# A change to a kernel

A Trainium2 kernel in raw Bass. Each change is traced through the code before it is run; then its result is given, and at the end why.

## The inputs

From the reference program:

~~~python
kernel_name = 'mk_conv_attn_hybrid_d4_conv_nchw512_r4_3b1ea1'
~~~

The reference program's inputs, by name, type and shape:

~~~text
x: float32 [256, 128, 7, 7]
L0_conv_gamma: float32 [128]
L0_conv_beta: float32 [128]
L0_conv_w_qkv: float32 [128, 384]
L0_conv_rel_table: float32 [13, 13, 8]
L0_conv_w_out: float32 [128, 128]
L0_conv_b_out: float32 [128]
L1_conv_gn_scale: float32 [128]
L1_conv_gn_bias: float32 [128]
L1_conv_wq: float32 [128, 128]
L1_conv_bq: float32 [128]
L1_conv_wk: float32 [128, 128]
L1_conv_bk: float32 [128]
L1_conv_wv: float32 [128, 128]
L1_conv_bv: float32 [128]
L1_conv_wp: float32 [128, 128]
L1_conv_bp: float32 [128]
L2_ffn_Wg: float32 [128, 8]
L2_ffn_bg: float32 [8]
L2_ffn_W1: float32 [8, 128, 192]
L2_ffn_b1: float32 [8, 192]
L2_ffn_W2: float32 [8, 192, 128]
L2_ffn_b2: float32 [8, 128]
L3_attn_Wq: float32 [128, 128]
L3_attn_bq: float32 [128]
L3_attn_Wk: float32 [128, 128]
L3_attn_bk: float32 [128]
L3_attn_Wv: float32 [128, 128]
L3_attn_bv: float32 [128]
L3_ffn_Wr: float32 [8, 128]
L3_ffn_br: float32 [8]
L3_ffn_W1: float32 [8, 128, 512]
L3_ffn_b1: float32 [8, 512]
L3_ffn_W2: float32 [8, 512, 128]
L3_ffn_b2: float32 [8, 128]
~~~

## The kernel

This version passes the check below. Parts that the changes do not touch are left out, as marked.

~~~python
from contextlib import ExitStack
import concourse.bass as bass
from concourse import mybir
F32 = mybir.dt.float32
F32R = mybir.dt.float32r
U32 = mybir.dt.uint32
ALU = mybir.AluOpType
ACT = mybir.ActivationFunctionType
AX_X = mybir.AxisListType.X
C = 128
N = 49
IMAGES = 256
GI = 8
T = GI * N
NG = IMAGES // GI
PAIRS = GI // 2
# ... lines 17 to 20 left out
B1 = 64
R = B1 + N
# ... lines 23 to 25 left out
def due(count):
    assert isinstance(count, int) or count.min_val > 0, "a wait that could be for nothing"
    return not isinstance(count, int) or count > 0
def over_groups(eng, body, head=2, tail=2):
    for g in range(head):
        body(g, g % 2)
    with eng.Fori(head // 2, (NG - tail) // 2) as i:
        for j in range(2):
            body(i * 2 + j, j)
    for g in range(NG - tail, NG):
        body(g, g % 2)
def exists(g):
    return not isinstance(g, int) or g < NG
def cols(g):
    return bass.ds(g * T, T) if not isinstance(g, int) else slice(g * T, g * T + T)
# ... lines 41 to 43 left out
    def __init__(self, nc, prefix):
        self.nc, self.prefix, self.held = nc, prefix, []
# ... lines 46 to 60 left out
        def _(sp):
            for dst, src in loads:
                sp.dma_start(dst, src).then_inc(loaded, 16)
            sp.wait_ge(loaded, 16 * len(loads))
def heads_phase(nc, sh, a, kind, x_in):
# ... lines 66 to 69 left out
    SW = HEADS * sum(widths)
    NS = len(scales)
    X, ident, mean_w = sh.X, sh.ident, sh.mean_w
    with ExitStack() as ctx:
        def sb(name, shape, dt=F32):
            return ctx.enter_context(nc.sbuf_tensor(f"{kind}_{name}", shape, dt))
        sem = ctx.enter_context(PhaseSemaphores(nc, kind))
        pj = [ctx.enter_context(nc.psum_tensor(f"{kind}_pj{i}", [C, 512], F32)) for i in range(2)]
        vps = ctx.enter_context(nc.psum_tensor(f"{kind}_vps", [C, 4, C], F32))
        sps = [ctx.enter_context(nc.psum_tensor(f"{kind}_sps{i}", [C, 512], F32)) for i in range(2)]
        ptps = ctx.enter_context(nc.psum_tensor(f"{kind}_ptps", [C, 512], F32))
        ops_ = [ctx.enter_context(nc.psum_tensor(f"{kind}_ops{i}", [C, 512], F32)) for i in range(2)]
# ... lines 82 to 85 left out
        cen = [sb(f"cen{i}", [C, T]) for i in range(2)]
        sq = sb("sq", [C, T])
        rs = sb("rs", [C, T])
        xn = [sb(f"xn{i}", [C, T]) for i in range(2)]
        twice = sb("twice", [C, GI, 2, N])
        qt = [sb(f"qt{i}", [C, T]) for i in range(2)]
        kt = sb("kt", [C, T])
        kbd = [sb(f"kbd{i}", [C, GI, HEADS, N]) for i in range(2)]
        vbd = [sb(f"vbd{i}", [S2, GI, C]) for i in range(2)]
        sc = [sb(f"sc{i}", [R, SW]) for i in range(2)]
        pr = [sb(f"pr{i}", [R, SW]) for i in range(4)]
        mx = [sb(f"mx{i}", [R, NS * HEADS]) for i in range(2)]
        sm = [sb(f"sm{i}", [R, NS * HEADS]) for i in range(2)]
        rc = [sb(f"rc{i}", [R, NS * HEADS]) for i in range(2)]
        pt = [sb(f"pt{i}", [S2, HP * R]) for i in range(2)]
        ot = sb("ot", [C, T])
# ... lines 102 to 109 left out
        wloaded, wready, bmm = sem("weights_loaded"), sem("weights_ready"), sem("bias_products")
        x_loaded = [sem(f"x_loaded{i}") for i in range(2)]
        mean_done, cen_done, sq_done, var_done = sem("mean"), sem("centred"), sem("squared"), sem("variance")
        ln_done, rs_done, xn_done, pos_done = sem("logvar"), sem("rstd"), sem("normed"), sem("positioned")
        q_mm, k_mm, q_done, k_done, kbd_done = sem("q_mm"), sem("k_mm"), sem("q_out"), sem("k_out"), sem("kbd")
        v_mm, v_done, twice_done = sem("v_mm"), sem("v_out"), sem("twice")
        s_mm, add_done, max_done, sub_done, exp_done = sem("s_mm"), sem("biased"), sem("maxed"), sem("shifted"), sem("exped")
        sum_done, rec_done, prob_done, merged = sem("summed"), sem("recip"), sem("probs"), sem("merged")
        t_mm, t_done, pv_mm, o_done, out_mm, res_done = sem("t_mm"), sem("t_out"), sem("pv_mm"), sem("o_out"), sem("out_mm"), sem("residual")
# ... lines 119 to 121 left out
        block = ctx.enter_context(nc.Block())
# ... lines 123 to 152 left out
            def mean(g, j):
                if not exists(g):
                    return
                landed(pe, g, j)
                if due(g):
                    pe.wait_ge(q_done, g)
                pe.matmul(pj[0][:, 0:T], mean_w[:, :], X[:, cols(g)], start=True, stop=True).then_inc(mean_done, 1)
            def var(g, j):
                if not exists(g):
                    return
                pe.wait_ge(sq_done, g + 1)
                pe.wait_ge(cen_done, g + 1)
                pe.matmul(pj[0][:, 0:T], mean_w[:, :], sq[:, :], start=True, stop=True).then_inc(var_done, 1)
# ... lines 166 to 222 left out
            def out(g):
                if not window or (isinstance(g, int) and g < 0):
                    return
                pe.wait_ge(o_done, g + 1)
                pe.wait_ge(k_done, g + 3 if exists(g + 2) else NG)
                if due(g):
                    pe.wait_ge(res_done, g)
                pe.matmul(pj[1][:, 0:T], wo[:, :], ot[:, :], start=True, stop=True).then_inc(out_mm, 1)
# ... lines 231 to 269 left out
        def _(dve):
# ... lines 271 to 377 left out
            def body(g, j):
# ... lines 379 to 396 left out
        def _(pool):
# ... lines 398 to 407 left out
            def probs(n, p):
                pool.wait_ge(rec_done, n + 1)
                for i in range(NS):
                    v = pr[p][:, offs[i]:offs[i] + HEADS * widths[i]].rearrange("q (h k) -> q h k", h=HEADS)
                    last = pool.tensor_tensor(v, v, rc[p % 2][:, i * HEADS:(i + 1) * HEADS][:, :, None].to_broadcast([R, HEADS, widths[i]]),
# ... lines 413 to 423 left out
            def body(g, j):
                for p in range(PAIRS):
                    probs(g * PAIRS + p, p)
                    keys(g + 1, 1 - j, p)
            over_groups(pool, body)
        @block.scalar
        def _(act):
            act.preload_act_table_set(EXP_SET)
            act.wait_ge(wready, 4)
            def square(g, j):
                if not exists(g):
                    return
                act.wait_ge(cen_done, g + 1)
                if due(g):
                    act.wait_ge(var_done, g)
                act.activation(sq[:, :], cen[j][:, :], ACT.Square).then_inc(sq_done, 1)
            def rstd(g, j):
# ... lines 441 to 463 left out
            def expo(g, j, p):
                if not exists(g):
                    return
                n = g * PAIRS + p
                act.wait_ge(sub_done, n + 1)
                if due(n - 3):
                    act.wait_ge(t_mm, n - 3)
                act.activation(pr[p][:, :], sc[p % 2][:, :], ACT.Exp).then_inc(exp_done, 1)
            def turned(n, p):
                if isinstance(n, int) and n < 0:
                    return
                act.wait_ge(t_mm, n + 1)
                if due(n - 1):
                    act.wait_ge(pv_mm, n - 1)
                act.activation(pt[p % 2][:, :], ptps[0:S2, 0:HP * R], ACT.Copy).then_inc(t_done, 1)
            def o_out(g, j):
                if isinstance(g, int) and g < 0:
                    return
                act.wait_ge(pv_mm, (g + 1) * PAIRS)
                if window:
                    if due(g):
                        act.wait_ge(out_mm, g)
                    act.activation(ot[:, :], ops_[j][:, 0:T], ACT.Copy).then_inc(o_done, 1)
                else:
                    if due(g):
                        act.wait_ge(res_done, g)
                    act.activation(ot[:, :], ops_[j][:, 0:T], ACT.Identity, bias=b_use[:, 2:3],
                                   scale=1.0 / NS).then_inc(o_done, 1)
            square(0, 0)
            rstd(0, 0)
            q_out(0, 0)
            square(1, 1)
            rstd(1, 1)
            expo(0, 0, 0)
            def body(g, j):
                for p in range(PAIRS):
# ... lines 500 to 510 stand in the diff
                        square(g + 2, j)
                    if p == 3:
                        rstd(g + 2, j)
# ... lines 514 to 565 stand in the diff
                for dst, src in loads:
                    sp.dma_start(dst, src).then_inc(wloaded, 16)
        @block.tensor
        def _(pe):
            if conv:
                pe.wait_ge(wloaded, 16 * len(loads))
                for m in range(3):
                    last = pe.matmul(sps[:, m:m + 1], w[:, m * C:(m + 1) * C], b_in[:, 5:6], start=(m == 0), stop=True,
                                     skip_group_check=True)
                last.then_inc(bmm, 1)
                pe.wait_ge(wready, 2)
# ... lines 577 to 695 stand in the diff
                dve.tensor_tensor(b_use[:, 0:3], sps[:, 0:3], b_in[:, 0:3], ALU.add).then_inc(wready, 1)
                dve.tensor_scalar(w[:, 0:3 * C], w[:, 0:3 * C], b_in[:, 4:5], None, ALU.mult).then_inc(wready, 1)
# ... lines 698 to 833 stand in the diff
                    act.wait_ge(s_mm, g)
# ... lines 835 to 873 stand in the diff
    with ExitStack() as ctx:
        def sb(name, shape, dt=F32):
            return ctx.enter_context(nc.sbuf_tensor(f"{kind}_{name}", shape, dt))
        def ps(name, shape):
            return ctx.enter_context(nc.psum_tensor(f"{kind}_{name}", shape, F32))
        sem = ctx.enter_context(PhaseSemaphores(nc, kind))
        NT = T // TT
        mean_ps = [ps(f"mean{i}", [C, 512]) for i in range(2)]
        var_ps = [ps(f"var{i}", [C, 512]) for i in range(2)]
        log_ps = [ps(f"log{i}", [TT, 512]) for i in range(2)]
        gt_ps = [ps(f"gt{i}", [C, 512]) for i in range(2)]
        cen = [sb(f"cen{i}", [C, T]) for i in range(2)]
        sq = sb("sq", [C, T])
        rs = [sb(f"rs{i}", [C, T]) for i in range(2)]
        xn = [sb(f"xn{i}", [C, T]) for i in range(2)]
# ... lines 889 to 899 left out
        mean_done, cen_done, sq_done, var_done = sem("mean"), sem("centred"), sem("squared"), sem("variance")
        ln_done, rs_done, xn_done, keep_done = sem("logvar"), sem("rstd"), sem("normed"), sem("kept")
        log_mm, exp_done, gt_mm, hi_done, gt_done = sem("logits"), sem("exped"), sem("turned"), sem("high"), sem("split")
        small = sem("small_steps")
        stored = [sem(f"stored{i}") for i in range(2)]
        STEPS = 11
        block = ctx.enter_context(nc.Block())
        @block.tensor
        def _(pe):
            def mean(g, j):
                if not exists(g):
                    return
                if due(g - 1):
                    pe.wait_ge(cen_done, g - 1)
                pe.matmul(mean_ps[j][:, 0:T], mean_w[:, :], X[:, cols(g)], start=True, stop=True).then_inc(mean_done, 1)
            def var(g, j):
                if not exists(g):
                    return
                pe.wait_ge(sq_done, g + 1)
                if due(g - 1):
                    pe.wait_ge(ln_done, g - 1)
                pe.matmul(var_ps[j][:, 0:T], mean_w[:, :], sq[:, :], start=True, stop=True).then_inc(var_done, 1)
            def logits(g, j):
# ... lines 923 to 925 left out
                for t in range(NT):
                    last = pe.matmul(log_ps[j][:, t * EXPERTS:(t + 1) * EXPERTS], xn[j][:, t * TT:(t + 1) * TT], wg[:, :],
                                     start=True, stop=True, skip_group_check=True)
                last.then_inc(log_mm, 1)
            def turn(g, j):
# ... lines 931 to 935 left out
                for t in range(NT):
                    last = pe.transpose(gt_ps[j][0:EXPERTS, t * TT:(t + 1) * TT], comb[j][:, t, :], ident[0:TT, 0:TT])
# ... lines 938 to 941 left out
            def body(g, j):
                mean(g + 2, j)
                logits(g, j)
                var(g + 1, 1 - j)
                turn(g - 1, 1 - j)
# ... lines 947 to 949 left out
        def _(act):
            act.preload_act_table_set(EXP_SET)
            def square(g, j):
                if not exists(g):
                    return
                act.wait_ge(cen_done, g + 1)
                if due(g):
                    act.wait_ge(var_done, g)
                act.activation(sq[:, :], cen[j][:, :], ACT.Square).then_inc(sq_done, 1)
            def rstd(g, j):
# ... lines 960 to 969 left out
            def body(g, j):
                square(g + 1, 1 - j)
                rstd(g + 1, 1 - j)
                act.wait_ge(xn_done, g + 1)
                act.activation(XN[:, cols(g)], xn[j][:, :], ACT.Copy).then_inc(keep_done, 1)
                act.wait_ge(small, g * STEPS + 4)
                act.activation(ex[j][:, :], gap[j][:, :], ACT.Exp).then_inc(exp_done, 1)
            over_groups(act, body)
        @block.vector
        def _(dve):
            def centre(g, j):
# ... lines 981 to 988 left out
            def norm(g, j):
# ... lines 990 to 1000 left out
            def choose(g, j):
# ... lines 1002 to 1005 left out
                for t in range(NT):
                    last = dve.max(top[:, t, :], lg[:, t, :])
                step(g, 2, last)
                split(g - 1, 1 - j)
                for t in range(NT):
                    last = dve.max_index(idx[:, t, :], top[:, t, :], lg[:, t, :])
# ... lines 1012 to 1041 left out
            def body(g, j):
                norm(g + 1, 1 - j)
                choose(g, j)
                weigh(g, j)
# ... lines 1046 to 1058 left out
def experts_phase(nc, sh, kind, gates_dram, w1, b1, w2, b2, func, out_dram):
    X, XN = sh.X, sh.XN
    F = w1.shape[1]
    NC = F // C
    PIECE = 512
# ... lines 1064 to 1067 left out
    with ExitStack() as ctx:
        def sb(name, shape, dt=F32):
            return ctx.enter_context(nc.sbuf_tensor(f"{kind}_{name}", shape, dt))
        def ps(name, shape):
            return ctx.enter_context(nc.psum_tensor(f"{kind}_{name}", shape, F32))
        sem = ctx.enter_context(PhaseSemaphores(nc, kind))
        hps = [ps(f"hps{i}", [C, 512]) for i in range(4)]
        gps = [ps(f"gps{i}", [C, 512]) for i in range(2)]
        ops_ = [ps(f"ops{i}", [C, 512]) for i in range(2)]
# ... lines 1077 to 1099 left out
        hh_done, h_split, o_mm, res_done, stored = sem("hh"), sem("h_split"), sem("out_mm"), sem("residual"), sem("stored")
        block = ctx.enter_context(nc.Block())
# ... lines 1102 to 1129 left out
            def body(g, j):
                load_gates(g + 2, j)
# ... lines 1132 to 1135 left out
        def _(pe):
# ... lines 1137 to 1179 left out
            def ahead(g, j, k):
                if k + LA < NC:
                    gate(g, j, k + LA)
                    hidden(g, j, k + LA)
                else:
                    gate(g + 1, 1 - j, k + LA - NC)
                    hidden(g + 1, 1 - j, k + LA - NC)
# ... lines 1187 to 1189 left out
            def body(g, j):
                for k in range(NC):
                    ahead(g, j, k)
                    output(g, j, k)
            over_groups(pe, body)
        @block.scalar
        def _(act):
# ... lines 1197 to 1204 left out
            def body(g, j):
# ... lines 1206 to 1222 left out
        def _(pool):
            def body(g, j):
# ... lines 1225 to 1234 left out
        def _(dve):
# ... lines 1236 to 1251 left out
            def residual(g, j):
                if isinstance(g, int) and g < 0:
                    return
                dve.wait_ge(o_mm, (g + 1) * NC)
                dve.tensor_tensor(X[:, cols(g)], ops_[j][:, 0:T], X[:, cols(g)], ALU.add).then_inc(res_done, 1)
# ... lines 1257 to 1260 left out
            dve.tensor_tensor(b2l[:, :], b2r[:, :], b2h[:, :].bitcast(F32), ALU.subtract).then_inc(small_split, 2)
# ... lines 1262 to 1264 left out
            def body(g, j):
                first = isinstance(g, int) and g == 0
                for k in range(NC):
# ... lines 1268 to 1271 left out
                    if on_dve(k):
# ... lines 1273 to 1275 left out
                        dve.tensor_tensor(act_h[k % 4][:, :], act_h[k % 4][:, :], gs[(k // per) % 2][:, :], ALU.mult).then_inc(gated[1], 1)
# ... lines 1277 to 1284 left out
                    dve.wait_ge(hh_done, n + 1)
                    dve.tensor_tensor(hl[k % 4][:, :], act_h[k % 4][:, :], hh[k % 4][:, :].bitcast(F32), ALU.subtract).then_inc(h_split, 1)
                    if k == NC // 2:
                        split_x(g + 1, 1 - j)
                    if k == 1:
                        residual(g - 1, 1 - j)
            over_groups(dve, body)
            residual(NG - 1, 1)
def build(nc, a, out):
    sh = Shared()
    gates = nc.dram_tensor("gates", (NG * 16, T), F32, kind="Internal").ap()
    with ExitStack() as ctx:
# ... lines 1297 to 1303 stand in the diff
        sh.wg2, sh.wg3 = sb("wg2", [C, EXPERTS]), sb("wg3", [C, EXPERTS])
# ... lines 1305 to 1311 stand in the diff
            (sh.bg2[:, :], a["L2_ffn_bg"].to_broadcast([TT, EXPERTS])),
            (sh.bg3[:, :], a["L3_ffn_br"].to_broadcast([TT, EXPERTS]))])
        heads_phase(nc, sh, a, "window", a["x"])
        if PHASES >= 2:
            single_phase(nc, sh, a, "conv")
        if PHASES >= 3:
            single_phase(nc, sh, a, "token")
        if PHASES >= 4:
            with nc.sbuf_tensor("XN2", [C, IMAGES * N], F32) as sh.XN:
                gate_phase(nc, sh, "g2", gates)
                experts_phase(nc, sh, "moe2", gates, a["L2_ffn_W1"], a["L2_ffn_b1"], a["L2_ffn_W2"], a["L2_ffn_b2"], ACT.Gelu, None)
        if PHASES >= 5:
            heads_phase(nc, sh, a, "scales", None)
        if PHASES >= 6:
            with nc.sbuf_tensor("XN3", [C, IMAGES * N], F32) as sh.XN:
                gate_phase(nc, sh, "g3", gates)
                experts_phase(nc, sh, "moe3", gates, a["L3_ffn_W1"], a["L3_ffn_b1"], a["L3_ffn_W2"], a["L3_ffn_b2"],
                              ACT.Gelu_apprx_tanh, out)
        else:
            with nc.semaphore("dbg") as dbg, nc.Block() as block:
                @block.sync
                def _(sp):
                    sp.dma_start(out.rearrange("b c n -> c b n"), sh.X[:, :].rearrange("c (b n) -> c b n", n=N)).then_inc(dbg, 16)
                    sp.wait_ge(dbg, 16)
PHASES = 6
def constants():
    import numpy as np
# ... lines 1339 to 1344 stand in the diff
    one["c_iota8"] = np.tile(np.arange(EXPERTS, dtype=f), (TT, 1))
    inv = f(10000.0) ** (np.arange(0, C, 2, dtype=f) / f(C))
    ang = np.arange(N, dtype=f)[:, None] / inv
    one["c_pos"] = np.ascontiguousarray(np.concatenate([np.sin(ang), np.cos(ang)], -1).T.astype(f))
    one["c_eps5"], one["c_eps6"] = np.full((C, 1), 1e-5, f), np.full((C, 1), 1e-6, f)
    one["c_zeros"] = np.zeros((B1 - N, HEADS * N), f)
    for name, width, spread in (("c_sel2", 192, 1536), ("c_sel3", 128, 1024)):
        row = (np.arange(EXPERTS)[:, None] == np.arange(spread)[None, :] // width).astype(f)
        one[name] = np.concatenate([row, row])
    return one
def layout(inputs):
# ... lines 1356 to 1384 left out
~~~

## The check

Each version is built for the chip and then run in the instruction-level simulator with its race detector on. The run must end, and the outputs must be finite and agree with the reference within bounds. A version can fail by a data race, a semaphore race, a deadlock, NaN or inf, wrong values, a read of memory that it has not written, or a refusal by the build. The simulator fills memory that was never written with NaN and refuses most reads of bytes that still belong to an earlier tile.

## Change 1, to the kernel above

~~~diff
--- before.py
+++ after.py
@@ -500,11 +500,11 @@
                     n = g * PAIRS + p
                     if p == 0:
                         q_out(g + 1, 1 - j)
-                    turned(n - 1, (p - 1) % 4)
                     if p < 3:
                         expo(g, j, p + 1)
                     else:
                         expo(g + 1, 1 - j, 0)
+                    turned(n - 1, (p - 1) % 4)
                     if p == 1:
                         o_out(g - 1, 1 - j)
                     if p == 2:
@@ -514,52 +514,68 @@
             over_groups(act, body)
             turned(NG * PAIRS - 1, 3)
             o_out(NG - 1, 1)
+def over_steps(eng, body, lead, lag=1):
+    for s in range(-lead, 4):
+        body(Step(s, s))
+    with eng.Fori(1, (NG - lead) // 4) as i:
+        for j in range(4):
+            body(Step(i * 4 + j, j))
+    for s in range((NG - lead) // 4 * 4, NG + lag):
+        body(Step(s, s))
+class Step:
+    def __init__(self, g, remainder):
+        self.g, self.r = g, remainder % 4
+    def ahead(self, k):
+        return Step(self.g + k, self.r + k)
+    def exists(self):
+        return not isinstance(self.g, int) or 0 <= self.g < NG
 def single_phase(nc, sh, a, kind):
     conv = kind == "conv"
-    X, ident, mean_w = sh.X, sh.ident, sh.mean_w
+    X, ident = sh.X, sh.ident
+    LEAD = 4
     with ExitStack() as ctx:
         def sb(name, shape, dt=F32):
             return ctx.enter_context(nc.sbuf_tensor(f"{kind}_{name}", shape, dt))
         def ps(name, shape):
             return ctx.enter_context(nc.psum_tensor(f"{kind}_{name}", shape, F32))
         sem = ctx.enter_context(PhaseSemaphores(nc, kind))
-        st = ps("st", [C, 512])
-        pjq, pjk = ps("pjq", [C, 512]), ps("pjk", [C, 512])
-        vps = ps("vps", [C, GI, C])
-        sps, ptps, ops_ = ps("sps", [C, 512]), ps("ptps", [C, 512]), ps("ops", [C, 512])
+        if conv:
+            st, pjq, pjk = ps("st", [C, 512]), ps("pjq", [C, 512]), ps("pjk", [C, 512])
+        else:
+            cps = [ps(f"cen{i}", [C, 512]) for i in range(2)]
+            st = ps("st", [C, 512])
+        vps = ps("vps", [C, 4, C])
+        sps, ptps, ops_ = ps("sps", [C, 512]), ps("ptps", [C, 512]), ps("ops", [C, 2, 512])
         if conv:
             w = sb("w", [C, 4 * C])
             b_in = sb("b_in", [C, 6])
             b_use = sb("b_use", [C, 4])
-            csum = sb("csum", [C, GI])
+            csum, ssum = sb("csum", [C, GI]), sb("ssum", [C, GI])
+            cen = [sb(f"cen{i}", [C, T]) for i in range(2)]
+            qt, kt, ot = sb("qt", [C, T]), sb("kt", [C, T]), sb("ot", [C, T])
             loads = [(w[:, i * C:(i + 1) * C], a[f"L1_conv_{n}"]) for i, n in enumerate(("wq", "wk", "wv", "wp"))]
             loads += [(b_in[:, i:i + 1], a[f"L1_conv_{n}"]) for i, n in enumerate(("bq", "bk", "bv", "bp", "gn_scale", "gn_bias"))]
-            ssum = sb("ssum", [C, GI])
-        cen = [sb(f"cen{i}", [C, T]) for i in range(2)]
         sq = sb("sq", [C, T])
         rs = sb("rs", [C, GI if conv else T])
-        xn = [sb(f"xn{i}", [C, T]) for i in range(2)]
-        qt = sb("qt", [C, T]) if conv else None
-        kt = sb("kt", [C, T]) if conv else None
-        vt = sb("vt", [N, GI, C])
-        sc = sb("sc", [R, PAIRS * N])
-        pr = sb("pr", [R, PAIRS * N])
-        mx, sm, rc = sb("mx", [R, PAIRS]), sb("sm", [R, PAIRS]), sb("rc", [R, PAIRS])
-        pt = sb("pt", [N, PAIRS * R])
-        ot = sb("ot", [C, T]) if conv else None
-        wloaded, wready, bmm = sem("weights_loaded"), sem("weights_ready"), sem("bias_products")
+        xn = [sb(f"xn{i}", [C, GI, B1]) for i in range(2)]
+        vt = [sb(f"vt{i}", [R, 4, C]) for i in range(4)]
+        sc = sb("sc", [R, PAIRS, N])
+        pr = [sb(f"pr{i}", [R, PAIRS, B1]) for i in range(2)]
+        mx, sm = sb("mx", [R, PAIRS]), sb("sm", [R, PAIRS])
+        rc = [sb(f"rc{i}", [R, PAIRS]) for i in range(2)]
+        pt = [sb(f"pt{i}", [C, 2 * R]) for i in range(2)]
+        wloaded, wready, bmm, zeroed = sem("weights_loaded"), sem("weights_ready"), sem("bias_products"), sem("zeroed")
         csum_done, mean_done, cen_done, sq_done, ssum_done = sem("csum"), sem("mean"), sem("centred"), sem("squared"), sem("ssum")
         var_done, ln_done, rs_done, xn_done = sem("variance"), sem("logvar"), sem("rstd"), sem("normed")
         q_mm, k_mm, q_done, k_done, v_mm, v_done = sem("q_mm"), sem("k_mm"), sem("q_out"), sem("k_out"), sem("v_mm"), sem("v_out")
         s_mm, max_done, sub_done, exp_done = sem("s_mm"), sem("maxed"), sem("shifted"), sem("exped")
         sum_done, rec_done, prob_done = sem("summed"), sem("recip"), sem("probs")
         t_mm, t_done, pv_mm, o_done, out_mm, res_done = sem("t_mm"), sem("t_out"), sem("pv_mm"), sem("o_out"), sem("out_mm"), sem("residual")
-        k_ready = k_done if conv else xn_done
-        final_mm = out_mm if conv else pv_mm
-        vt_read = pv_mm
         block = ctx.enter_context(nc.Block())
         def images(ap):
             return ap.rearrange("c (b n) -> c b n", n=N)
+        def mrn(ap):
+            return ap.rearrange("c (m r n) -> c r m n", r=2, n=N)
         if conv:
             @block.sync
             def _(sp):
@@ -577,119 +593,135 @@
                 pe.matmul(sps[:, 3:4], w[:, 3 * C:4 * C], b_use[:, 2:3], start=True, stop=True,
                           skip_group_check=True).then_inc(bmm, 1)
                 pe.wait_ge(wready, 3)
-            def mean(g, j):
-                if not exists(g):
-                    return
-                if due(g):
-                    pe.wait_ge(ln_done, g)
+            pe.wait_ge(zeroed, 4)
+            def mean(at):
+                g = at.g
+                if not at.exists():
+                    return
                 if conv:
+                    if due(g - 1):
+                        pe.wait_ge(ln_done, g - 1)
                     pe.wait_ge(csum_done, g + 1)
                     pe.matmul(st[:, 0:GI], sh.group_w[:, :], csum[:, :], start=True, stop=True).then_inc(mean_done, 1)
                 else:
-                    if not (isinstance(g, int) and g < 2):
-                        if due(g):
-                            pe.wait_ge(xn_done, g)
-                        if due(2 * (g - 1)):
-                            pe.wait_ge(v_done, 2 * (g - 1))
-                        if due(g - 1):
-                            pe.wait_ge(prob_done, g - 1)
-                        if due(g - 2):
-                            pe.wait_ge(t_done, g - 2)
-                    pe.matmul(st[:, 0:T], mean_w[:, :], X[:, cols(g)], start=True, stop=True).then_inc(mean_done, 1)
-            def var(g, j):
-                if not exists(g):
-                    return
-                pe.wait_ge(cen_done, g + 1)
+                    if due(g - 1):
+                        pe.wait_ge(xn_done, g - 1)
+                    pe.matmul(cps[at.r % 2][:, 0:T], sh.centre_w[:, :], X[:, cols(g)], start=True, stop=True).then_inc(mean_done, 1)
+            def var(at):
+                g = at.g
+                if not at.exists():
+                    return
                 if conv:
+                    pe.wait_ge(cen_done, g + 2 if at.ahead(1).exists() else NG)
                     pe.wait_ge(ssum_done, g + 1)
                     pe.matmul(st[:, 0:GI], sh.group_w[:, :], ssum[:, :], start=True, stop=True).then_inc(var_done, 1)
                 else:
                     pe.wait_ge(sq_done, g + 1)
-                    pe.matmul(st[:, 0:T], mean_w[:, :], sq[:, :], start=True, stop=True).then_inc(var_done, 1)
-            def project(g, j):
-                if not exists(g):
-                    return
-                if conv or isinstance(g, int):
+                    if due(g):
+                        pe.wait_ge(ln_done, g)
+                    pe.matmul(st[:, 0:T], sh.mean_w[:, :], sq[:, :], start=True, stop=True).then_inc(var_done, 1)
+            def queries(at):
+                g = at.g
+                if not at.exists() or not conv:
+                    return
+                x = xn[at.r % 2][:, :, 0:N]
+                pe.wait_ge(xn_done, g + 1)
+                if due(g - 3):
+                    pe.wait_ge(res_done, g - 3)
+                if due(g):
+                    pe.wait_ge(q_done, g)
+                pe.matmul(pjq[:, 0:T], w[:, 0:C], x, start=True, stop=True).then_inc(q_mm, 1)
+                if due(g):
+                    pe.wait_ge(k_done, g)
+                pe.matmul(pjk[:, 0:T], w[:, C:2 * C], x, start=True, stop=True).then_inc(k_mm, 1)
+            def tokens(at):
+                g = at.g
+                if not at.exists():
+                    return
+                x = xn[at.r % 2]
+                pe.wait_ge(xn_done, g + 1)
+                if due(g):
+                    pe.wait_ge(v_done, g)
+                for mq in range(4):
+                    if conv:
+                        for r, m in ((0, B1), (1, N)):
+                            last = pe.matmul(vps[B1 * r:B1 * r + m, mq, :], x[:, 2 * mq + r, 0:m], w[:, 2 * C:3 * C],
+                                             start=True, stop=True, skip_group_check=True)
+                    else:
+                        last = pe.transpose(vps[:, mq, :], x[:, 2 * mq:2 * mq + 2, :].rearrange("c b n -> c (b n)"), ident[:, :])
+                last.then_inc(v_mm, 1)
+            def scores(at):
+                g = at.g
+                if not at.exists():
+                    return
+                if conv:
+                    pe.wait_ge(k_done, g + 1)
+                else:
                     pe.wait_ge(xn_done, g + 1)
-                    if due(2 * g):
-                        pe.wait_ge(v_done, 2 * g)
-                if conv:
-                    if due(g - 1):
-                        pe.wait_ge(res_done, g - 1)
-                    if due(g):
-                        pe.wait_ge(prob_done, g)
-                    if due(g - 1):
-                        pe.wait_ge(t_done, g - 1)
-                    pe.matmul(pjq[:, 0:T], w[:, 0:C], xn[j][:, :], start=True, stop=True).then_inc(q_mm, 1)
-                    if due(g):
-                        pe.wait_ge(k_done, g)
-                    pe.matmul(pjk[:, 0:T], w[:, C:2 * C], xn[j][:, :], start=True, stop=True).then_inc(k_mm, 1)
-                for b in range(GI):
-                    a = b * N
-                    if conv:
-                        last = pe.matmul(vps[0:N, b, :], xn[j][:, a:a + N], w[:, 2 * C:3 * C], start=True, stop=True,
+                if due(g):
+                    pe.wait_ge(sub_done, g)
+                for p in range(PAIRS):
+                    for m, rows in ((0, B1), (1, N)):
+                        b = 4 * m + p
+                        if conv:
+                            q, k = qt[:, b * N:b * N + rows], kt[:, b * N:b * N + N]
+                        else:
+                            q, k = xn[at.r % 2][:, b, 0:rows], xn[at.r % 2][:, b, 0:N]
+                        last = pe.matmul(sps[B1 * m:B1 * m + rows, p * N:(p + 1) * N], q, k, start=True, stop=True,
                                          skip_group_check=True)
-                    else:
-                        last = pe.transpose(vps[0:N, b, :], xn[j][:, a:a + N], ident[:, :])
-                    if b % 4 == 3:
-                        last.then_inc(v_mm, 1)
-            def scores(g, j):
-                if not exists(g):
-                    return
-                pe.wait_ge(k_ready, g + 1)
-                if conv:
-                    pe.wait_ge(q_done, g + 1)
-                if due(g):
-                    pe.wait_ge(sub_done, g)
-                q, k = (qt, kt) if conv else (xn[j], xn[j])
-                for p in range(PAIRS):
-                    for im, m in ((0, B1), (1, N)):
-                        a = (2 * p + im) * N
-                        last = pe.matmul(sps[B1 * im:B1 * im + m, p * N:(p + 1) * N], q[:, a:a + m], k[:, a:a + N],
-                                         start=True, stop=True, skip_group_check=True)
                 last.then_inc(s_mm, 1)
-            def turn(g):
-                if isinstance(g, int):
-                    pe.wait_ge(prob_done, g + 1)
-                    if due(g):
-                        pe.wait_ge(t_done, g)
-                for p in range(PAIRS):
-                    last = pe.transpose(ptps[0:N, p * R:(p + 1) * R], pr[:, p * N:(p + 1) * N], ident[0:R, 0:R])
+            def turn(at):
+                g = at.g
+                if not at.exists():
+                    return
+                pe.wait_ge(prob_done, g + 1)
+                if due(g):
+                    pe.wait_ge(t_done, g)
+                for q in range(2):
+                    last = pe.transpose(ptps[:, q * R:(q + 1) * R], pr[at.r % 2][:, 2 * q:2 * q + 2, :].rearrange("t p k -> t (p k)"),
+                                        ident[0:R, 0:R])
                 last.then_inc(t_mm, 1)
-            def values(g):
+            def values(at):
+                g = at.g
+                if not at.exists():
+                    return
                 pe.wait_ge(t_done, g + 1)
-                pe.wait_ge(v_done, 2 * g + 2)
+                pe.wait_ge(v_done, g + 1)
                 if due(g):
                     pe.wait_ge(o_done if conv else res_done, g)
-                for b in range(GI):
-                    last = pe.matmul(ops_[:, b * N:(b + 1) * N], vt[:, b, :], pt[:, (b // 2) * R + B1 * (b % 2):(b // 2) * R + B1 * (b % 2) + N],
-                                     start=True, stop=True, skip_group_check=True)
+                for m in range(2):
+                    for q in range(2):
+                        for r in range(2):
+                            rows = slice(B1 * r, B1 * r + N)
+                            last = pe.matmul(ops_[:, r, (2 * m + q) * N:(2 * m + q + 1) * N], vt[at.r][rows, 2 * m + q, :],
+                                             pt[at.r % 2][rows, q * R + B1 * m:q * R + B1 * m + N],
+                                             start=True, stop=True, skip_group_check=True)
                 last.then_inc(pv_mm, 1)
-            def out(g):
-                if not conv:
+            def out(at):
+                g = at.g
+                if not at.exists() or not conv:
                     return
                 pe.wait_ge(o_done, g + 1)
-                pe.wait_ge(q_done, g + 2 if exists(g + 1) else NG)
+                pe.wait_ge(q_done, g + 4 if at.ahead(3).exists() else NG)
                 if due(g):
                     pe.wait_ge(res_done, g)
                 pe.matmul(pjq[:, 0:T], w[:, 3 * C:4 * C], ot[:, :], start=True, stop=True).then_inc(out_mm, 1)
-            mean(0, 0)
-            var(0, 0)
-            project(0, 0)
-            mean(1, 1)
-            scores(0, 0)
-            var(1, 1)
-            def body(g, j):
-                mean(g + 2, j)
-                project(g + 1, 1 - j)
-                turn(g)
-                scores(g + 1, 1 - j)
-                values(g)
-                var(g + 2, j)
-                out(g)
-            over_groups(pe, body)
+            def body(s):
+                scores(s.ahead(1))
+                values(s.ahead(-1))
+                turn(s)
+                mean(s.ahead(4))
+                queries(s.ahead(2))
+                tokens(s.ahead(2))
+                var(s.ahead(3))
+                out(s.ahead(-1))
+            over_steps(pe, body, LEAD)
         @block.vector
         def _(dve):
+            for i in range(2):
+                dve.memset(xn[i][:, :, :], 0.0).then_inc(zeroed, 1)
+                dve.memset(pr[i][:, :, :], 0.0).then_inc(zeroed, 1)
+            dve.wait_ge(zeroed, 4)
             if conv:
                 dve.wait_ge(wloaded, 16 * len(loads))
                 dve.wait_ge(bmm, 1)
@@ -698,136 +730,141 @@
                 dve.wait_ge(bmm, 2)
                 dve.tensor_tensor(b_use[:, 3:4], sps[:, 3:4], b_in[:, 3:4], ALU.add).then_inc(wready, 1)
                 dve.tensor_scalar(b_use[:, 0:1], b_use[:, 0:1], C ** -0.5, None, ALU.mult).then_inc(wready, 1)
-            def sums(g, j):
-                if not exists(g) or not conv:
+            def sums(at):
+                g = at.g
+                if not at.exists() or not conv:
                     return
                 if due(g):
                     dve.wait_ge(mean_done, g)
                 dve.tensor_reduce(csum[:, :], images(X[:, cols(g)]), AX_X, ALU.add).then_inc(csum_done, 1)
-            def centre(g, j):
-                if not exists(g):
+            def centre(at):
+                g = at.g
+                if not at.exists() or not conv:
                     return
                 dve.wait_ge(mean_done, g + 1)
                 if due(g - 1):
                     dve.wait_ge(sq_done, g - 1)
-                if due(g - 1):
                     dve.wait_ge(xn_done, g - 1)
-                if conv:
-                    dve.tensor_tensor(images(cen[j][:, :]), images(X[:, cols(g)]), st[:, 0:GI][:, :, None].to_broadcast([C, GI, N]),
-                                      ALU.subtract).then_inc(cen_done, 1)
-                else:
-                    dve.tensor_tensor(cen[j][:, :], X[:, cols(g)], st[:, 0:T], ALU.subtract).then_inc(cen_done, 1)
-            def squares(g, j):
-                if not exists(g) or not conv:
+                dve.tensor_tensor(images(cen[at.r % 2][:, :]), images(X[:, cols(g)]), st[:, 0:GI][:, :, None].to_broadcast([C, GI, N]),
+                                  ALU.subtract).then_inc(cen_done, 1)
+            def squares(at):
+                g = at.g
+                if not at.exists() or not conv:
                     return
                 dve.wait_ge(sq_done, g + 1)
                 if due(g):
                     dve.wait_ge(var_done, g)
                 dve.tensor_reduce(ssum[:, :], images(sq[:, :]), AX_X, ALU.add).then_inc(ssum_done, 1)
-            def norm(g, j):
-                if not exists(g):
+            def norm(at):
+                g, x = at.g, xn[at.r % 2][:, :, 0:N]
+                if not at.exists():
                     return
                 dve.wait_ge(rs_done, g + 1)
-                if due(2 * g - 2):
-                    dve.wait_ge(v_mm, 2 * g - 2)
-                if due(g - 1):
-                    dve.wait_ge(s_mm, g - 1)
+                if due(g - 1):
+                    dve.wait_ge(v_mm, g - 1)
+                    dve.wait_ge(k_mm if conv else s_mm, g - 1)
                 if conv:
-                    dve.tensor_tensor(images(xn[j][:, :]), images(cen[j][:, :]), rs[:, :][:, :, None].to_broadcast([C, GI, N]),
+                    dve.tensor_tensor(x, images(cen[at.r % 2][:, :]), rs[:, :][:, :, None].to_broadcast([C, GI, N]),
                                       ALU.mult).then_inc(xn_done, 1)
                 else:
-                    dve.tensor_tensor(xn[j][:, :], cen[j][:, :], rs[:, :], ALU.mult).then_inc(xn_done, 1)
-            def v_out(g, j):
-                if not exists(g):
-                    return
-                if due(g):
-                    dve.wait_ge(vt_read, g)
-                for half in range(2):
-                    dve.wait_ge(v_mm, 2 * g + half + 1)
-                    dve.tensor_copy(vt[:, 4 * half:4 * half + 4, :], vps[0:N, 4 * half:4 * half + 4, :]).then_inc(v_done, 1)
-            def pairs(ap):
-                return ap.rearrange("q (p k) -> q p k", k=N)
-            def shift(g, j):
-                if not exists(g):
-                    return
+                    dve.tensor_tensor(x, images(cps[at.r % 2][:, 0:T]), images(rs[:, :]), ALU.mult).then_inc(xn_done, 1)
+            def v_out(at):
+                g = at.g
+                if not at.exists():
+                    return
+                dve.wait_ge(v_mm, g + 1)
+                if due(g - 3):
+                    dve.wait_ge(pv_mm, g - 3)
+                dve.tensor_copy(vt[at.r][:, :, :], vps[0:R, :, :]).then_inc(v_done, 1)
+            def shift(at):
+                g = at.g
+                if not at.exists():
+                    return
+                s3 = sps[0:R, 0:PAIRS * N].rearrange("t (p k) -> t p k", k=N)
                 dve.wait_ge(s_mm, g + 1)
                 if due(g):
                     dve.wait_ge(sub_done, g)
-                dve.tensor_reduce(mx[:, :], pairs(sps[0:R, 0:PAIRS * N]), AX_X, ALU.max).then_inc(max_done, 1)
+                dve.tensor_reduce(mx[:, :], s3, AX_X, ALU.max).then_inc(max_done, 1)
                 dve.wait_ge(max_done, g + 1)
                 if due(g):
                     dve.wait_ge(exp_done, g)
-                dve.tensor_tensor(pairs(sc[:, :]), pairs(sps[0:R, 0:PAIRS * N]), mx[:, :][:, :, None].to_broadcast([R, PAIRS, N]),
-                                  ALU.subtract).then_inc(sub_done, 1)
-            def probs(g, j):
-                if not exists(g):
+                dve.tensor_tensor(sc[:, :, :], s3, mx[:, :][:, :, None].to_broadcast([R, PAIRS, N]), ALU.subtract).then_inc(sub_done, 1)
+            def total(at):
+                g = at.g
+                if not at.exists():
                     return
                 dve.wait_ge(exp_done, g + 1)
                 if due(g):
                     dve.wait_ge(rec_done, g)
-                dve.tensor_reduce(sm[:, :], pairs(pr[:, :]), AX_X, ALU.add).then_inc(sum_done, 1)
+                dve.tensor_reduce(sm[:, :], pr[at.r % 2][:, :, 0:N], AX_X, ALU.add).then_inc(sum_done, 1)
                 dve.wait_ge(sum_done, g + 1)
-                if due(g):
-                    dve.wait_ge(prob_done, g)
-                dve.reciprocal(rc[:, :], sm[:, :]).then_inc(rec_done, 1)
-                dve.wait_ge(rec_done, g + 1)
-                dve.tensor_tensor(pairs(pr[:, :]), pairs(pr[:, :]), rc[:, :][:, :, None].to_broadcast([R, PAIRS, N]),
-                                  ALU.mult).then_inc(prob_done, 1)
-            def residual(g):
-                dve.wait_ge(final_mm, g + 1)
+                if due(g - 1):
+                    dve.wait_ge(prob_done, g - 1)
+                dve.reciprocal(rc[at.r % 2][:, :], sm[:, :]).then_inc(rec_done, 1)
+            def residual(at):
+                g = at.g
+                if not at.exists():
+                    return
+                dve.wait_ge(out_mm if conv else pv_mm, g + 1)
                 if conv:
                     dve.scalar_tensor_tensor(out=X[:, cols(g)], in0=pjq[:, 0:T], scalar=b_use[:, 3:4], in1=X[:, cols(g)],
                                              op0=ALU.add, op1=ALU.add).then_inc(res_done, 1)
                 else:
-                    dve.tensor_tensor(X[:, cols(g)], ops_[:, 0:T], X[:, cols(g)], ALU.add).then_inc(res_done, 1)
-            sums(0, 0)
-            centre(0, 0)
-            squares(0, 0)
-            norm(0, 0)
-            sums(1, 1)
-            centre(1, 1)
-            v_out(0, 0)
-            squares(1, 1)
-            shift(0, 0)
-            norm(1, 1)
-            probs(0, 0)
-            sums(2, 0)
-            def body(g, j):
-                centre(g + 2, j)
-                shift(g + 1, 1 - j)
-                squares(g + 2, j)
-                v_out(g + 1, 1 - j)
-                probs(g + 1, 1 - j)
-                norm(g + 2, j)
-                residual(g)
-                sums(g + 3, 1 - j)
-            over_groups(dve, body, tail=4)
+                    dve.tensor_tensor(mrn(X[:, cols(g)]), ops_[:, :, 0:4 * N].rearrange("c r (m n) -> c r m n", n=N),
+                                      mrn(X[:, cols(g)]), ALU.add).then_inc(res_done, 1)
+            def body(s):
+                sums(s.ahead(4))
+                shift(s.ahead(1))
+                squares(s.ahead(3))
+                centre(s.ahead(4))
+                if not conv:
+                    residual(s.ahead(-1))
+                v_out(s.ahead(2))
+                total(s.ahead(1))
+                norm(s.ahead(3))
+                if conv:
+                    residual(s.ahead(-1))
+            over_steps(dve, body, LEAD)
             dve.wait_ge(res_done, NG)
+        @block.gpsimd
+        def _(pool):
+            def body(s):
+                at = s.ahead(1)
+                if not at.exists():
+                    return
+                p = pr[at.r % 2][:, :, 0:N]
+                pool.wait_ge(rec_done, at.g + 1)
+                pool.tensor_tensor(p, p, rc[at.r % 2][:, :][:, :, None].to_broadcast([R, PAIRS, N]), ALU.mult).then_inc(prob_done, 1)
+            over_steps(pool, body, LEAD)
         @block.scalar
         def _(act):
             act.preload_act_table_set(EXP_SET)
+            act.wait_ge(zeroed, 4)
             if conv:
                 act.wait_ge(wready, 4)
-            def square(g, j):
-                if not exists(g):
-                    return
-                act.wait_ge(cen_done, g + 1)
+            def square(at):
+                g = at.g
+                if not at.exists():
+                    return
+                act.wait_ge(cen_done if conv else mean_done, g + 1)
                 if due(g):
                     act.wait_ge(ssum_done if conv else var_done, g)
-                act.activation(sq[:, :], cen[j][:, :], ACT.Square).then_inc(sq_done, 1)
-            def rstd(g, j):
-                if not exists(g):
-                    return
+                src = cen[at.r % 2][:, :] if conv else cps[at.r % 2][:, 0:T]
+                act.activation(sq[:, :], src, ACT.Square).then_inc(sq_done, 1)
+            def rstd(at):
+                g = at.g
+                if not at.exists():
+                    return
+                width, eps = (GI, sh.eps6) if conv else (T, sh.eps5)
                 act.wait_ge(var_done, g + 1)
                 if due(g):
                     act.wait_ge(xn_done, g)
-                width = GI if conv else T
-                eps = sh.eps6 if conv else sh.eps5
                 act.activation(rs[:, :], st[:, 0:width], ACT.Ln, bias=eps[:, 0:1]).then_inc(ln_done, 1)
                 act.wait_ge(ln_done, g + 1)
                 act.activation(rs[:, :], rs[:, :], ACT.Exp, scale=-0.5).then_inc(rs_done, 1)
-            def qk_out(g, j):
-                if not exists(g) or not conv:
+            def qk_out(at):
+                g = at.g
+                if not at.exists() or not conv:
                     return
                 act.wait_ge(q_mm, g + 1)
                 if due(g):
@@ -835,39 +872,38 @@
                 act.activation(qt[:, :], pjq[:, 0:T], ACT.Identity, bias=b_use[:, 0:1], scale=C ** -0.5).then_inc(q_done, 1)
                 act.wait_ge(k_mm, g + 1)
                 act.activation(kt[:, :], pjk[:, 0:T], ACT.Identity, bias=b_use[:, 1:2]).then_inc(k_done, 1)
-            def expo(g, j):
-                if not exists(g):
+            def expo(at):
+                g = at.g
+                if not at.exists():
                     return
                 act.wait_ge(sub_done, g + 1)
-                if due(g):
-                    act.wait_ge(t_mm, g)
-                act.activation(pr[:, :], sc[:, :], ACT.Exp).then_inc(exp_done, 1)
-            def turned(g):
+                if due(g - 1):
+                    act.wait_ge(t_mm, g - 1)
+                act.activation(pr[at.r % 2][:, :, 0:N], sc[:, :, :], ACT.Exp).then_inc(exp_done, 1)
+            def turned(at):
+                g = at.g
+                if not at.exists():
+                    return
                 act.wait_ge(t_mm, g + 1)
-                if due(g):
-                    act.wait_ge(pv_mm, g)
-                act.activation(pt[:, :], ptps[0:N, 0:PAIRS * R], ACT.Copy).then_inc(t_done, 1)
-            def o_out(g):
-                if not conv:
+                if due(g - 1):
+                    act.wait_ge(pv_mm, g - 1)
+                act.activation(pt[at.r % 2][:, :], ptps[:, 0:2 * R], ACT.Copy).then_inc(t_done, 1)
+            def o_out(at):
+                g = at.g
+                if not at.exists() or not conv:
                     return
                 act.wait_ge(pv_mm, g + 1)
                 if due(g):
                     act.wait_ge(out_mm, g)
-                act.activation(ot[:, :], ops_[:, 0:T], ACT.Copy).then_inc(o_done, 1)
-            square(0, 0)
-            rstd(0, 0)
-            qk_out(0, 0)
-            square(1, 1)
-            expo(0, 0)
-            rstd(1, 1)
-            def body(g, j):
-                square(g + 2, j)
-                qk_out(g + 1, 1 - j)
-                turned(g)
-                expo(g + 1, 1 - j)
-                o_out(g)
-                rstd(g + 2, j)
-            over_groups(act, body)
+                act.activation(mrn(ot[:, :]), ops_[:, :, 0:4 * N].rearrange("c r (m n) -> c r m n", n=N), ACT.Copy).then_inc(o_done, 1)
+            def body(s):
+                o_out(s.ahead(-1))
+                expo(s.ahead(1))
+                turned(s)
+                square(s.ahead(4))
+                qk_out(s.ahead(2))
+                rstd(s.ahead(3))
+            over_steps(act, body, LEAD)
 def gate_phase(nc, sh, kind, gates_dram):
     X, XN, ident, mean_w = sh.X, sh.XN, sh.ident, sh.mean_w
     wg, bg = (sh.wg2, sh.bg2) if kind == "g2" else (sh.wg3, sh.bg3)
@@ -1297,7 +1333,8 @@
         def sb(name, shape):
             return ctx.enter_context(nc.sbuf_tensor(name, shape, F32))
         sh.X = sb("X", [C, IMAGES * N])
-        sh.ident, sh.mean_w, sh.group_w = sb("ident", [C, C]), sb("mean_w", [C, C]), sb("group_w", [C, C])
+        sh.ident, sh.group_w = sb("ident", [C, C]), sb("group_w", [C, C])
+        sh.mean_w, sh.centre_w = sb("mean_w", [C, C]), sb("centre_w", [C, C])
         sh.kmask, sh.vmask = sb("kmask", [C, HEADS]), sb("vmask", [S2, C])
         sh.iota8, sh.pos = sb("iota8", [TT, EXPERTS]), sb("pos", [C, N])
         sh.eps5, sh.eps6 = sb("eps5", [C, 1]), sb("eps6", [C, 1])
@@ -1305,7 +1342,7 @@
         sh.bg2, sh.bg3 = sb("bg2", [TT, EXPERTS]), sb("bg3", [TT, EXPERTS])
         sh.sel_dram = {"moe2": a["c_sel2"], "moe3": a["c_sel3"]}
         load_constants(nc, [
-            (sh.ident[:, :], a["c_ident"]), (sh.mean_w[:, :], a["c_mean_w"]), (sh.group_w[:, :], a["c_group_w"]),
+            (sh.ident[:, :], a["c_ident"]), (sh.mean_w[:, :], a["c_mean_w"]), (sh.centre_w[:, :], a["c_centre_w"]), (sh.group_w[:, :], a["c_group_w"]),
             (sh.kmask[:, :], a["c_kmask"]), (sh.vmask[:, :], a["c_vmask"]), (sh.iota8[:, :], a["c_iota8"]),
             (sh.pos[:, :], a["c_pos"]), (sh.eps5[:, :], a["c_eps5"]), (sh.eps6[:, :], a["c_eps6"]),
             (sh.wg2[:, :], a["L2_ffn_Wg"]), (sh.wg3[:, :], a["L3_ffn_Wr"]),
@@ -1339,6 +1376,7 @@
     f = np.float32
     c = np.arange(C)
     one = {"c_ident": np.eye(C, dtype=f), "c_mean_w": np.full((C, C), 1.0 / C, f)}
+    one["c_centre_w"] = one["c_ident"] - one["c_mean_w"]
     one["c_group_w"] = np.where(c[:, None] // 4 == c[None, :] // 4, f(1.0 / (4 * N)), f(0)).astype(f)
     one["c_kmask"] = (c[:, None] // HD == np.arange(HEADS)[None, :]).astype(f)
     one["c_vmask"] = (np.arange(S2)[:, None] // N == c[None, :] // HD % 2).astype(f)
~~~

### Trace

1. Hunks in order.
 - Heads `body` on ScalarE: `turned(n - 1, ...)` moves behind `expo`.
 - `over_steps` and `Step` arrive. `single_phase` gets new PSUM (`cps`, 4-slot `vps`, two-bank `ops_`), padded `xn` and `pr`, four `vt`, two `pr`, `rc` and `pt`, and `zeroed`.
 - PE, DVE and ScalarE bodies are rewritten, and the probability multiply moves to GpSimd.
 - `build` adds `centre_w` (512 B per partition), a load, and `c_centre_w = ident - mean_w`.

2. Loop trips. NG = 32, LEAD = 4: static s = -4..3, `Fori(1, 7)` gives s = 4..27, static s = 28..32. The deepest lookahead in the loop is 27+4 = 31, in bounds. The smallest counts given to `due` there are `g - 3` with g = s+2 (3) and g = s-1 (3), all positive, so its assert holds. `lag=1` makes s = 32 run `ahead(-1)` = 31. Remainders come from s mod 4, so slots agree.

3. PSUM space. Conv: st, pjq, pjk, vps (4·128·4 = 2048 B), sps, ptps, ops (2 banks) = 8. Token: two cps, st, vps, sps, ptps, ops (2) = 8. Exactly full.

4. Index algebra. Scores put image b = 4m+p at rows 64m, column p. `turn` joins p = 2q+r, so row 64r+k of `ptps` is the key and column q·R+64m+n the query. Tokens place image 2·mq+r at `vps` rows 64r. `values` pairs `vt[rows, 2m+q]` with that `pt` slice: image 2(2m+q)+r = 4m+2q+r on both sides. Output bank r, slot 2m+q, matches `mrn`. The numbers agree.

5. Do `values` matmuls from row tiles at partitions 0 and 64 share a bank? The Trainium skill's PSUM page says different row tiles may not access one bank together. `ops_[:, r, ...]` gives each r its own 2 KiB bank. Both operands start at the same partition.

6. Unwritten bytes. `xn` and `pr` are memset whole, four increments, and PE, DVE and ScalarE wait for `zeroed` 4; GpSimd comes behind `rec_done`. Later writes touch only 0:49, so pads stay zero. `vps` rows 0..112 are covered by 64+49 rows in conv and by 128 in token. `qt` reads reach 3·49+64 = 211 of 392. `ptps` is written on all 128 rows by 226 columns. `ops_` 0:196 is filled in both banks. Nothing unwritten is read.

7. Conv `st` is shared by `mean` and `var`. `var(g)` waits `cen_done` g+2, so centre(g+1) has read; `mean(g+2)` waits `ln_done` g+1, so Ln(g) has read. At the start, `mean(1)` has `due(0)` false: can it overwrite what centre(0) reads? It waits `csum_done` 2, raised by sums(1), which stands behind centre(0) in the VectorE queue. The Trainium skill calls VectorE a strict FIFO with a drain between ops, so sums(1) starting implies centre(0) has consumed its input. `dve.max` in the gate phase also signals only on its last instruction. The hazard is closed by order, though not by an own semaphore.

8. `pjq`, conv. In step s, queries(s+2) follows out(s-2), whose reader is residual(s-2), count s-1. The wait is `res_done` g-3 = s-1: exact. out(s-1) follows queries(s+2), whose reader count is s+3; the wait is `q_done` g+4 = s+3, and NG once s+2 reaches 32. `pjk` waits `k_done` g. `scores` waits `k_done` only; `qt` is written by the instruction before `kt` on ScalarE, also a strict FIFO, so this serves both.

9. Slot reuse.
 - `vt[r]` reused after four: `pv_mm` g-3.
 - `pt` after two: `pv_mm` g-1.
 - `pr` after two: `t_mm` g-1, which follows the GpSimd write and the sum.
 - `rc`: `prob_done` g-1. `sm`: `rec_done` g.
 - `xn`: `v_mm` g-1, plus `k_mm` g-1 (behind q_mm) or `s_mm` g-1.
 - `cen`: `sq_done` and `xn_done` g-1. `sq`: `ssum_done` or `var_done` g. `rs`: `xn_done` g.
 - Token `cps`: `xn_done` g-1, transitively behind Square. Token `st`: `ln_done` g.
 Each count names the last reader.

10. Does a step deadlock? Conv, step s. scores(s+1) needs k_done s+2 (previous step). values(s-1) needs t_done s (ScalarE step s-1). turn(s) needs prob_done s+1 from pool step s-1. mean(s+4) needs sums(s+4), first on DVE. DVE then runs shift(s+1), squares(s+3) (sq from step s-1) and centre(s+4). var(s+3) gets both its counts. ScalarE: o_out(s-1), expo(s+1), turned(s), square(s+4), qk_out(s+2), rstd(s+3). norm(s+3) waits for rstd. out(s-1) gets q_done s+3, then residual(s-1) ends the step. No cycle. Token: residual(s-1) precedes v_out and needs values(s-1), second on PE; square(s+4) needs var(s+3) count s+4, whose square is a step older. Also acyclic.

11. Start and end. At s = -4 mean(0) runs; s = -3 gives var(0), which waits cen_done 2 from centre(1), after mean(1). At s = 28, `ahead(1)` of var(31) does not exist, so NG = 32. Last residual(31) at s = 32; values(31) there needs t_done 32 from s = 31. All reachable.

12. Operand legality. The GpSimd op touches SBUF only. The token `norm` and the token residual have one PSUM input each. `mrn` views have three free dims; the skill's 4-D operand layout and three-pattern form hold them. Reading two banks in one instruction is allowed by the advanced page. The moving operand `xn[:, :, 0:N]` is [C, 8, 49] against a flat 392-column output; counts match, and whether the builder compares shapes cannot be seen.

13. Values. `centre_w` is symmetric, so `centre_w.T @ X` is X minus the channel mean; the variance still uses `mean_w` on squares. Padding query rows give finite softmax rows that `values` never reads. SBUF growth outside this phase is 512 B; the experts' total cannot be formed from printed lines.

14. Heads reorder. expo(n+1) now goes ahead of turned(n-1). expo needs `sub_done` n+2 and `t_mm` n-2. If PE issued scores(n+1) only behind values(n-1), a cycle would arise. That PE body is left out, so it stays open; `pr` has four slots and `sc` two, so the buffers permit expo's lead.

15. Weighing. No printed line yields a fault. The riskiest new access is the `pjq` reuse, closed by `pe.wait_ge(q_done, g + 4 ...)` and `res_done, g - 3`. The residual risks are the hidden heads PE order and builder shape checks. The forecast is that the version should pass.

Verdict before the run: it passes the check (chance of passing: 77 in 100).

### Result

The version passed the check.

## Why change 1 passed

A near version deadlocked:

~~~text
DeadlockException: Deadlock detected!
simulate(): machine quiescent with 9 timeline(s) still parked — deadlock:
  Core 0: DVE waits for PE, PE waits for DVE.
  The program has branches, so an instruction said to be still to come may never run.
  Core 0: DVE is stuck at I-2703 (TensorCopy, kernel.py:778): conv_v_mm (Sem117) is 3 and must be >= 4. PE I-2104 (Matmult, kernel.py:648) would add 1, but comes 11 instructions after I-2091, where PE is stuck; 8 more instructions would add to it.
[cut]
~~~

From that version to this one:

~~~diff
--- before.py
+++ after.py
@@ -627,6 +627,6 @@
                 x = xn[at.r % 2][:, :, 0:N]
                 pe.wait_ge(xn_done, g + 1)
-                if due(g - 2):
-                    pe.wait_ge(res_done, g - 2)
+                if due(g - 3):
+                    pe.wait_ge(res_done, g - 3)
                 if due(g):
                     pe.wait_ge(q_done, g)
~~~

It could most easily have broken at the wait of `queries` on `pjq` in the conv phase. In step s the PE issues `queries(s+2)`, then `tokens(s+2)`, and `out(s-1)` last. VectorE issues `v_out(s+2)` before `residual(s-1)`.

`pe.wait_ge(res_done, g - 3)` with g = s+2 asks for s-1, which `residual(s-2)` gave one step earlier. That is also enough: the last writer of `pjq` that residual reads is `out(s-2)`.

The near version asked for g-2 = s, which only `residual(s-1)` of the same step gives. The wait first counts at g = 3, s = 1, for `res_done` 1. `residual(0)` stands behind `v_out(3)`, which needs `v_mm` 4 from `tokens(3)`, queued behind the blocked `queries(3)`. The message says this: `conv_v_mm` "is 3 and must be >= 4", with the increment 11 instructions after PE's I-2091. That I-2091 is `queries(3)` is likely, as its semaphore is not printed. `residual(0)` also needs `out_mm` 1 from `out(0)`, later still on PE.

The rule comes from code and message: a wait must not need an increment that stands, on any queue, behind work the waiter has yet to issue.

On a chip. No chip run of this version is shown, and a pass in the simulator leaves that open.

The trace in hindsight. The forecast was right. Step 8 decided it: `res_done` s-1 covers the last reader of `pjq`, and that count comes from the previous step. It called the wait "exact" for overwriting only. Step 10, the deadlock check, lists the waits of a conv step but omits this one, though asking for one count more closes a cycle.

Step 7 says "sums(1) starting implies centre(0) has consumed its input". The Trainium skill's VectorE page says an op that is not held starts earlier; the true support is the completion count `csum_done` 2 from the later op in a strict FIFO queue.

Step 6 says that `qt` reads reach 211 of 392. That is the end of the widened 64-column reads only; the m = 1 read of image 7 ends at 7·49+49 = 392, still in bounds and written.

Step 14 rested on left-out PE lines, and step 12 left shape checks open. The pass settles both for builder and simulator.

To carry over. When a pipelined kernel reuses a PSUM bank across queues, test each reuse wait twice: that its count covers the last reader, and that the increment giving it does not stand behind work queued after the waiter.
